# A change to a kernel

A Trainium2 kernel in Tile. Each change is traced through the code before it is run; then its result is given, and at the end why.

## The inputs

The reference program's inputs, by name, type and shape:

~~~text
x: float32 [16, 128, 256]
ctx_512: float32 [16, 128, 128]
itok_BxS2xS_0_7: int32 [16, 128, 128]
L0_attn_W_Q: float32 [16, 256, 64]
L0_attn_b_Q: float32 [16, 64]
L0_attn_W_K: float32 [16, 256, 64]
L0_attn_b_K: float32 [16, 64]
L0_attn_W_V: float32 [16, 256, 64]
L0_attn_b_V: float32 [16, 64]
L0_attn_W_O: float32 [16, 64, 256]
L0_attn_b_O: float32 [256]
L0_xattn_proj_in: float32 [8, 512, 256]
L0_xattn_proj_out: float32 [8, 256, 512]
L0_ffn_router_w: float32 [256, 16]
L0_ffn_wg_r: float32 [16, 256, 64]
L0_ffn_wu_r: float32 [16, 256, 64]
L0_ffn_wd_r: float32 [16, 64, 256]
L0_ffn_wg_s: float32 [2, 256, 128]
L0_ffn_wu_s: float32 [2, 256, 128]
L0_ffn_wd_s: float32 [2, 128, 256]
L1_attn_Wqkv: float32 [256, 768]
L1_attn_Wproj: float32 [256, 256]
L1_attn_bproj: float32 [256]
L1_xattn_Wq: float32 [256, 256]
L1_xattn_bq: float32 [256]
L1_xattn_Wk: float32 [128, 256]
L1_xattn_bk: float32 [256]
L1_xattn_Wv: float32 [128, 256]
L1_xattn_bv: float32 [256]
L1_xattn_Wo: float32 [256, 256]
L1_xattn_bo: float32 [256]
L1_ffn_gate_w: float32 [8, 256]
L1_ffn_gate_b: float32 [8]
L1_ffn_rms_w: float32 [8]
L1_ffn_w1: float32 [8, 256, 512]
L1_ffn_b1: float32 [8, 512]
L1_ffn_w2: float32 [8, 512, 256]
L1_ffn_b2: float32 [8, 256]
~~~

## The kernel

This version passes the check below.

~~~python
from contextlib import ExitStack
import concourse.bass as bass
import concourse.tile as tile
from concourse import mybir
from concourse.masks import make_identity
from concourse._compat import with_exitstack
F32 = mybir.dt.float32
I32 = mybir.dt.int32
AF = mybir.ActivationFunctionType
ALU = mybir.AluOpType
AX = mybir.AxisListType
P = 128
D = 256
KC = D // P
NB = 16
GB = 4
NG = NB // GB
T = GB * P
NH = 16
LAG = 2
EPS = 1e-5
EPS_RMS = 2.0 ** -23
@with_exitstack
def kernel_body(ctx: ExitStack, tc: tile.TileContext, a: dict, out: bass.AP):
    nc = tc.nc
    cp = ctx.enter_context(tc.tile_pool(name="const", bufs=1))
    wp = ctx.enter_context(tc.tile_pool(name="weights", bufs=9))
    xp = ctx.enter_context(tc.tile_pool(name="acts", bufs=5))
    p2 = ctx.enter_context(tc.tile_pool(name="p2", bufs=2))
    p3 = ctx.enter_context(tc.tile_pool(name="p3", bufs=3))
    p4 = ctx.enter_context(tc.tile_pool(name="p4", bufs=4))
    sp = ctx.enter_context(tc.tile_pool(name="small", bufs=4))
    ps = ctx.enter_context(tc.tile_pool(name="psum", bufs=2, space=bass.MemoryType.PSUM))
    def bank(tag):
        return ps.tile([P, T], F32, tag=tag, name=f"ps{tag}")
    def weight(name):
        return wp.tile([P, 2048], F32, tag="w8", name=name)
    def load_x(g):
        x = xp.tile([P, GB, D], F32, tag="x", name="x")
        nc.sync.dma_start(
            out=x, in_=a["x"][g * GB:(g + 1) * GB].rearrange("b p d -> p b d")
        )
        return x
    def load_w(name, *parts):
        w = weight(name)
        views, at = [], 0
        for part in parts:
            p_, r, c = part.shape
            v = w[:, at:at + r * c].rearrange("p (r c) -> p r c", r=r)
            nc.sync.dma_start(out=v, in_=part)
            views.append(v)
            at += r * c
        return views if len(views) > 1 else views[0]
    xs = [load_x(0)]
    wq0 = load_w("wq0", a["L0_attn_W_Q"])
    wk0 = load_w("wk0", a["L0_attn_W_K"])
    wv0 = load_w("wv0", a["L0_attn_W_V"])
    xs += [load_x(g) for g in range(1, NG)]
    wo0 = load_w("wo0", a["L0_attn_W_O"])
    def load_expert0(e):
        return load_w(f"we0_{e}", a["L0_xattn_proj_in"][e], a["L0_xattn_proj_out"][e])
    def load_expert1(e):
        return load_w(f"we1_{e}", a["L1_ffn_w1"][e], a["L1_ffn_w2"][e])
    ident = cp.tile([P, P], F32, tag="ident", name="ident")
    make_identity(nc, ident)
    ones = cp.tile([P, P], F32, tag="ones", name="ones")
    nc.gpsimd.memset(ones, 1.0)
    mhalf = cp.tile([P, GB], F32, tag="mhalf", name="mhalf")
    nc.gpsimd.memset(mhalf, -0.5)
    def keep_where(t, pattern, base, mult, fill):
        nc.gpsimd.affine_select(
            out=t, in_=t, pattern=pattern, compare_op=ALU.is_ge,
            fill=fill, base=base, channel_multiplier=mult,
        )
    def masks(name, fill, width):
        got = []
        for kind, kept, other in (("m", 1.0, 0.0), ("a", 0.0, fill)):
            t = cp.tile([P, P], F32, tag=name + kind, name=name + kind)
            nc.gpsimd.memset(t, kept)
            if width is None:
                keep_where(t, [[-1, P]], 0, 1, other)
            else:
                keep_where(t, [[-1, P]], width, 1, other)
                keep_where(t, [[1, P]], width, -1, other)
            got.append(t)
        return got
    causal = masks("causal", -100000.0, None)
    band = masks("band", -1000000000.0, 8)
    half = cp.tile([P, 2], F32, tag="half", name="half")
    nc.gpsimd.memset(half, 1.0)
    keep_where(half, [[-64, 2]], 0, 1, 0.0)
    keep_where(half, [[64, 2]], 63, -1, 0.0)
    hm = cp.tile([P, 8], F32, tag="hm", name="hm")
    nc.gpsimd.memset(hm, 1.0)
    keep_where(hm, [[-16, 8]], 0, 1, 0.0)
    keep_where(hm, [[16, 8]], 15, -1, 0.0)
    order = cp.tile([P, GB, 16], F32, tag="order", name="order")
    nc.gpsimd.iota(
        order, pattern=[[0, GB], [1, 16]], base=-16, channel_multiplier=0,
        allow_small_or_imprecise_dtypes=True,
    )
    def const(name, shape, src):
        t = cp.tile(shape, F32, tag=name, name=name)
        nc.gpsimd.dma_start(out=t, in_=src)
        return t
    def row(name):
        n = a[name].shape[1]
        return const("r_" + name, [1, n], a[name])
    def spread(name):
        n = a[name].shape[1]
        return const("b_" + name, [P, n], a[name].to_broadcast([P, n]))
    bq0 = const("bq0", [P, 8], a["L0_attn_b_Q"])
    bk0 = const("bk0", [P, 8], a["L0_attn_b_K"])
    bk0h = cp.tile([P, 2, 8], F32, tag="bk0h", name="bk0h")
    for h in range(2):
        nc.vector.tensor_scalar(bk0h[:, h, :], bk0, half[:, h:h + 1], None, ALU.mult)
    bv0 = spread("L0_attn_b_V")
    bo0 = row("L0_attn_b_O")
    ctxs = cp.tile([P, NB, P], F32, tag="ctx", name="ctx")
    nc.gpsimd.dma_start(out=ctxs, in_=a["ctx_512"].rearrange("b k s -> k b s"))
    rw = const("rw", [P, KC, 16], a["L0_ffn_router_w"])
    bp1 = row("L1_attn_bproj")
    bq1 = const("bq1", [P, KC], a["L1_xattn_bq"])
    bk1 = const("bk1", [P, KC], a["L1_xattn_bk"])
    bv1 = spread("L1_xattn_bv")
    bo1 = row("L1_xattn_bo")
    gw = const("gw", [P, KC, 8], a["L1_ffn_gate_w"])
    gb = row("L1_ffn_gate_b")
    rms = spread("L1_ffn_rms_w")
    b1 = const("b1", [P, 32], a["L1_ffn_b1"])
    b2 = const("b2", [8, D], a["L1_ffn_b2"])
    def transposed(x):
        xT = xp.tile([P, KC, T], F32, tag="xT", name="xT")
        for c in range(KC):
            pt = bank("D")
            for b in range(GB):
                nc.tensor.transpose(
                    pt[:, b * P:(b + 1) * P], x[:, b, c * P:(c + 1) * P], ident
                )
            if c == 0:
                nc.vector.tensor_copy(xT[:, c, :], pt)
            else:
                nc.scalar.copy(xT[:, c, :], pt)
        return xT
    class Norm:
        def __init__(self):
            self.r = xp.tile([P, GB, D], F32, tag="x", name="xn")
            self.mv = sp.tile([P, GB, 2], F32, tag="mv", name="mv")
        def add(self, b, x, y, scale=None):
            r = self.r[:, b, :]
            if scale is None:
                nc.vector.tensor_tensor(r, y, x[:, b, :], ALU.add)
            else:
                nc.vector.scalar_tensor_tensor(
                    out=r, in0=y, scalar=scale, in1=x[:, b, :],
                    op0=ALU.mult, op1=ALU.add,
                )
            st = sp.tile([P, 6], F32, tag="st", name="st")
            nc.vector.bn_stats(st, r)
            nc.vector.bn_aggr(self.mv[:, b, :], st)
        def done(self):
            ve = sp.tile([P, GB], F32, tag="ve", name="ve")
            nc.vector.tensor_scalar(ve, self.mv[:, :, 1], EPS, None, ALU.add)
            rstd = sp.tile([P, GB], F32, tag="rstd", name="rstd")
            nc.gpsimd.tensor_tensor(rstd, ve, mhalf, ALU.pow)
            for b in range(GB):
                nc.vector.tensor_scalar(
                    self.r[:, b, :], self.r[:, b, :],
                    self.mv[:, b, 0:1], rstd[:, b:b + 1], ALU.subtract, ALU.mult,
                )
            return self.r
    def project(pt, w, cols, xT):
        for c in range(KC):
            nc.tensor.matmul(
                pt, lhsT=w[:, c, cols], rhs=xT[:, c, :], start=c == 0, stop=c == KC - 1
            )
    def softmax(s, mask):
        if mask is not None:
            sm = p3.tile([P, 4, P], F32, tag="s", name="sm")
            wide = [m.unsqueeze(1).to_broadcast([P, 4, P]) for m in mask]
            nc.vector.tensor_tensor(sm, s, wide[0], ALU.mult)
            nc.gpsimd.tensor_tensor(sm, sm, wide[1], ALU.add)
            s = sm
        nmax = sp.tile([P, 4], F32, tag="nmax", name="nmax")
        nc.vector.tensor_reduce(nmax, s, AX.X, ALU.max, negate=True)
        e = p3.tile([P, 4, P], F32, tag="p", name="e")
        total = sp.tile([P, 4], F32, tag="total", name="total")
        for h in range(4):
            nc.scalar.activation(
                e[:, h, :], s[:, h, :], AF.Exp, bias=nmax[:, h:h + 1],
                accum_out=total[:, h:h + 1],
            )
        inv = sp.tile([P, 4], F32, tag="inv", name="inv")
        nc.vector.reciprocal(inv, total)
        return e, inv
    def attend(z, e, inv, v):
        width = z.shape[2]
        pt = bank("B").rearrange("p (h q) -> p h q", h=4)
        for h in range(4):
            nc.tensor.transpose(pt[:, h, :], e[:, h, :], ident)
        eT = p3.tile([P, 4, P], F32, tag="pt", name="eT")
        nc.scalar.copy(eT, pt)
        n = 4 * width
        pz = bank("D")[:, :n]
        for h in range(4):
            cols = slice(h * width, (h + 1) * width)
            nc.tensor.matmul(pz[:, cols], lhsT=eT[:, h, :], rhs=v[:, cols], start=True, stop=True)
        nc.vector.tensor_tensor(
            z, pz.rearrange("p (h e) -> p h e", h=4),
            inv.unsqueeze(2).to_broadcast([P, 4, width]), ALU.mult,
        )
    def turned(zT, z):
        pt = bank("D")[:, :D].rearrange("p (c q) -> p c q", c=2)
        for c in range(2):
            nc.tensor.transpose(pt[:, c, :], z[:, c * P:(c + 1) * P], ident)
        nc.scalar.copy(zT, pt)
    def pipelined(first, second, units):
        ahead = []
        for u in units:
            ahead.append((u, first(u)))
            if len(ahead) > LAG:
                u0, got = ahead.pop(0)
                second(u0, got)
        for u0, got in ahead:
            second(u0, got)
    def attention0(x, xT):
        norm = Norm()
        qkv = {}
        zT = [None] * 4
        def project_quad(j):
            qT = p2.tile([P, 2, T], F32, tag="qT", name="qT")
            kT = p2.tile([P, 2, 2, T], F32, tag="kT", name="kT")
            v = p2.tile([P, GB, D], F32, tag="v", name="v")
            for i in range(2):
                c = 2 * j + i
                cols = slice(c * P, (c + 1) * P)
                pq = bank("C")
                project(pq, wq0, cols, xT)
                nc.vector.tensor_scalar(
                    qT[:, i, :], pq, bq0[:, c:c + 1], 0.125, ALU.add, ALU.mult
                )
                pk = bank("C")
                project(pk, wk0, cols, xT)
                for h in range(2):
                    nc.scalar.activation(
                        kT[:, i, h, :], pk, AF.Identity,
                        bias=bk0h[:, h, c:c + 1], scale=half[:, h:h + 1],
                    )
            cols = slice(j * D, (j + 1) * D)
            for b in range(0, GB, 2):
                pv = bank("C").rearrange("p (b f) -> p b f", b=2)
                for i in range(2):
                    for c in range(KC):
                        nc.tensor.matmul(
                            pv[:, i, :], lhsT=xT[:, c, (b + i) * P:(b + i + 1) * P],
                            rhs=wv0[:, c, cols], start=c == 0, stop=c == KC - 1,
                        )
                nc.vector.tensor_tensor(
                    v[:, b:b + 2, :], pv,
                    bv0[:, cols].unsqueeze(1).to_broadcast([P, 2, D]), ALU.add,
                )
            qkv[j] = qT, kT, v
        def scores(u):
            j, b = u
            if b == 0:
                project_quad(j)
            qT, kT, _ = qkv[j]
            s = bank("A").rearrange("p (h k) -> p h k", h=4)
            at = slice(b * P, (b + 1) * P)
            for i in range(2):
                nc.tensor.matmul(
                    s[:, 2 * i:2 * i + 2, :], lhsT=qT[:, i, at], rhs=kT[:, i, :, at],
                    start=True, stop=True,
                )
            return softmax(s, causal)
        def values(u, got):
            j, b = u
            z = p2.tile([P, D], F32, tag="z", name="z")
            attend(z.rearrange("p (h e) -> p h e", h=4), *got, qkv[j][2][:, b, :])
            if b == 0:
                zT[j] = p4.tile([P, 2, T], F32, tag="big", name="zT")
            turned(zT[j][:, :, b * P:(b + 1) * P], z)
            if j == 3:
                po = bank("C")[:, :D]
                nc.tensor.matmul(po, lhsT=ones[0:1, :], rhs=bo0, start=True, stop=False)
                for c in range(8):
                    nc.tensor.matmul(
                        po, lhsT=zT[c // 2][:, c % 2, b * P:(b + 1) * P], rhs=wo0[:, c, :],
                        start=False, stop=c == 7,
                    )
                norm.add(b, x, po)
        pipelined(scores, values, [(j, b) for j in range(4) for b in range(GB)])
        return norm.done()
    def attention16(x, qT, kT, v, wo, bo, mask):
        norm = Norm()
        zs = {}
        blocks = {}
        def scores(u):
            b, j = u
            at = slice(b * P, (b + 1) * P)
            if j % 2 == 0:
                kb = p4.tile([P, 8, P], F32, tag="big", name="kb")
                nc.gpsimd.tensor_tensor(
                    kb, kT[:, j // 2, at].unsqueeze(1).to_broadcast([P, 8, P]),
                    hm.unsqueeze(2).to_broadcast([P, 8, P]), ALU.mult,
                )
                blocks[b, j // 2] = kb
            kb = blocks[b, j // 2]
            s = bank("A")
            nc.tensor.matmul(
                s, lhsT=qT[:, j // 2, at],
                rhs=kb[:, (j % 2) * 4:(j % 2) * 4 + 4, :].rearrange("p h k -> p (h k)"),
                start=True, stop=True,
            )
            return softmax(s.rearrange("p (h k) -> p h k", h=4), mask)
        def values(u, got):
            b, j = u
            if j == 0:
                zs[b] = p2.tile([P, D], F32, tag="z", name="z")
            cols = slice(j * 64, (j + 1) * 64)
            attend(zs[b][:, cols].rearrange("p (h e) -> p h e", h=4), *got, v[:, b, cols])
            if j == 3:
                zT = p3.tile([P, 2, P], F32, tag="pt", name="zT16")
                turned(zT, zs[b])
                po = bank("C")[:, :D]
                nc.tensor.matmul(po, lhsT=ones[0:1, :], rhs=bo, start=True, stop=False)
                for c in range(KC):
                    nc.tensor.matmul(
                        po, lhsT=zT[:, c, :], rhs=wo[:, c, :], start=False, stop=c == KC - 1
                    )
                norm.add(b, x, po)
        pipelined(scores, values, [(b, j) for b in range(GB) for j in range(4)])
        return norm.done()
    def queries16(xT, w, bias):
        qT = p2.tile([P, KC, T], F32, tag="qT", name="qT")
        for c in range(KC):
            pq = bank("C")
            project(pq, w, slice(c * P, (c + 1) * P), xT)
            if bias is None:
                nc.vector.tensor_scalar(qT[:, c, :], pq, 0.25, None, ALU.mult)
            else:
                nc.vector.tensor_scalar(
                    qT[:, c, :], pq, bias[:, c:c + 1], 0.25, ALU.add, ALU.mult
                )
        return qT
    def attention1(x, xT):
        wqkv, wo = w_attn1
        qT = queries16(xT, wqkv, None)
        kT = p2.tile([P, KC, T], F32, tag="kT", name="kT")
        for c in range(KC):
            pk = bank("C")
            project(pk, wqkv, slice(D + c * P, D + (c + 1) * P), xT)
            nc.scalar.copy(kT[:, c, :], pk)
        v = p2.tile([P, GB, D], F32, tag="v", name="v")
        for b in range(0, GB, 2):
            pv = bank("C").rearrange("p (b f) -> p b f", b=2)
            for i in range(2):
                for c in range(KC):
                    nc.tensor.matmul(
                        pv[:, i, :], lhsT=xT[:, c, (b + i) * P:(b + i + 1) * P],
                        rhs=wqkv[:, c, 2 * D:3 * D], start=c == 0, stop=c == KC - 1,
                    )
            nc.scalar.copy(v[:, b:b + 2, :], pv)
        return attention16(x, qT, kT, v, wo, bp1, band)
    def cross1(x, xT, g):
        wq, wk, wv, wo = w_cross1
        qT = queries16(xT, wq, bq1)
        pc = bank("D")
        for b in range(GB):
            nc.tensor.transpose(pc[:, b * P:(b + 1) * P], ctxs[:, g * GB + b, :], ident)
        cT = p3.tile([P, T], F32, tag="s", name="cT")
        nc.vector.tensor_copy(cT, pc)
        kT = p2.tile([P, KC, T], F32, tag="kT", name="kT")
        for c in range(KC):
            pk = bank("C")
            nc.tensor.matmul(
                pk, lhsT=wk[:, 0, c * P:(c + 1) * P], rhs=cT, start=True, stop=True
            )
            nc.scalar.activation(kT[:, c, :], pk, AF.Identity, bias=bk1[:, c:c + 1])
        v = p2.tile([P, GB, D], F32, tag="v", name="v")
        for b in range(0, GB, 2):
            pv = bank("C").rearrange("p (b f) -> p b f", b=2)
            for i in range(2):
                nc.tensor.matmul(
                    pv[:, i, :], lhsT=cT[:, (b + i) * P:(b + i + 1) * P], rhs=wv[:, 0, :],
                    start=True, stop=True,
                )
            nc.vector.tensor_tensor(
                v[:, b:b + 2, :], pv, bv1.unsqueeze(1).to_broadcast([P, 2, D]), ALU.add
            )
        return attention16(x, qT, kT, v, wo, bo1, None)
    def accumulate(hidden, down, n, start=None):
        acc = [bank(t)[:, :D] for t in "AABB"]
        if start is not None:
            for b in range(GB):
                start(acc[b])
        held = hidden(0)
        for i in range(n):
            ahead = hidden(i + 1) if i + 1 < n else None
            for b in range(GB):
                nc.tensor.matmul(
                    acc[b], lhsT=held[:, b * P:(b + 1) * P], rhs=down(i),
                    start=i == 0 and start is None, stop=i == n - 1,
                )
            held = ahead
        return acc
    def ensemble0(x, xT, g):
        it = p2.tile([P, GB, P], I32, tag="v", name="it")
        nc.sync.dma_start(
            out=it, in_=a["itok_BxS2xS_0_7"][g * GB:(g + 1) * GB].rearrange("b k s -> k b s")
        )
        cx = ctxs[:, g * GB:(g + 1) * GB, :].rearrange("p b s -> p (b s)")
        gates = {}
        def gate(e):
            chose = p3.tile([P, T], F32, tag="s", name="chose")
            nc.vector.scalar_tensor_tensor(
                out=chose, in0=it.rearrange("p b s -> p (b s)"), scalar=float(e), in1=cx,
                op0=ALU.is_equal, op1=ALU.mult,
            )
            pg = bank("D")
            nc.tensor.matmul(pg, lhsT=ones, rhs=chose, start=True, stop=True)
            gt = p3.tile([P, T], F32, tag="p", name="gt")
            nc.scalar.copy(gt, pg)
            return gt
        def hidden(i):
            e, c = divmod(i, 4)
            if i == 0:
                gates[0] = gate(0)
            if c == 1 and e < 7:
                gates[e + 1] = gate(e + 1)
            ph = bank("C")
            project(ph, w_exp0[e][0], slice(c * P, (c + 1) * P), xT)
            hT = p3.tile([P, T], F32, tag="pt", name="hT")
            nc.vector.scalar_tensor_tensor(
                out=hT, in0=ph, scalar=0.0, in1=gates[e], op0=ALU.max, op1=ALU.mult
            )
            return hT
        acc = accumulate(hidden, lambda i: w_exp0[i // 4][1][:, i % 4, :], 32)
        norm = Norm()
        for b in range(GB):
            norm.add(b, x, acc[b])
        return norm.done()
    def small(tag, n=16):
        return p2.tile([P, GB, n], F32, tag=tag, name=tag)
    def narrow(tag):
        return p2.tile([P, GB], F32, tag=tag, name=tag)
    def wide(t, n):
        return t.unsqueeze(2).to_broadcast([P, GB, n])
    def spreader():
        sel = p4.tile([16, 1024], F32, tag="big", name="sel")
        nc.gpsimd.memset(sel, 1.0)
        keep_where(sel, [[1, 1024]], 0, -64, 0.0)
        keep_where(sel, [[-1, 1024]], 63, 64, 0.0)
        return sel
    def route(xT):
        pl = bank("D")[:, :GB * 16].rearrange("p (b e) -> p b e", b=GB)
        for b in range(GB):
            for c in range(KC):
                nc.tensor.matmul(
                    pl[:, b, :], lhsT=xT[:, c, b * P:(b + 1) * P], rhs=rw[:, c, :],
                    start=c == 0, stop=c == KC - 1,
                )
        nm = narrow("r_nm")
        nc.vector.tensor_reduce(nm, pl, AX.X, ALU.max, negate=True)
        pr = small("r_p")
        nc.vector.tensor_tensor(pr, pl, wide(nm, 16), ALU.add)
        nc.scalar.activation(pr, pr, AF.Exp)
        tot = narrow("r_t")
        nc.vector.tensor_reduce(tot, pr, AX.X, ALU.add)
        nc.vector.reciprocal(tot, tot)
        nc.vector.tensor_tensor(pr, pr, wide(tot, 16), ALU.mult)
        def best(p, k):
            m = narrow(f"r_m{k}")
            nc.vector.tensor_reduce(m, p, AX.X, ALU.max)
            at = small(f"r_at{k}")
            nc.vector.tensor_tensor(at, p, wide(m, 16), ALU.is_equal)
            nc.vector.tensor_tensor(at, at, order, ALU.mult)
            first = narrow(f"r_f{k}")
            nc.vector.tensor_reduce(first, at, AX.X, ALU.min)
            one = small(f"r_o{k}")
            nc.vector.tensor_tensor(one, at, wide(first, 16), ALU.is_equal)
            return m, one
        m1, o1 = best(pr, 1)
        rest = small("r_rest")
        nc.vector.scalar_tensor_tensor(
            out=rest, in0=o1, scalar=-2.0, in1=pr, op0=ALU.mult, op1=ALU.add
        )
        m2, o2 = best(rest, 2)
        den = narrow("r_den")
        nc.vector.tensor_tensor(den, m1, m2, ALU.add)
        nc.vector.tensor_scalar(den, den, 1e-9, None, ALU.add)
        nc.vector.reciprocal(den, den)
        for m, o in ((m1, o1), (m2, o2)):
            nc.vector.tensor_tensor(m, m, den, ALU.mult)
            nc.vector.tensor_tensor(o, o, wide(m, 16), ALU.mult)
        nc.vector.tensor_tensor(o1, o1, o2, ALU.add)
        pt = bank("D")[0:16, :]
        for b in range(GB):
            nc.tensor.transpose(pt[:, b * P:(b + 1) * P], o1[:, b, :], ident)
        comb = p2.tile([16, T], F32, tag="qT", name="comb")
        nc.vector.tensor_copy(comb, pt)
        return comb
    def experts0(x, xT):
        wgr, wur, wdr = w_ffn0
        wgs, wus, wds = w_shared0
        comb = route(xT)
        def hidden(i):
            shared = i < 2
            j = i if shared else i - 2
            cols = slice(j * P, (j + 1) * P)
            pg = bank("C")
            project(pg, wgs if shared else wgr, cols, xT)
            pu = bank("D")
            project(pu, wus if shared else wur, cols, xT)
            sg = p3.tile([P, T], F32, tag="s", name="sg")
            nc.scalar.activation(sg, pg, AF.Silu)
            hT = p3.tile([P, T], F32, tag="pt", name="hT")
            if shared:
                nc.vector.tensor_tensor(hT, sg, pu, ALU.mult)
            else:
                pc = bank("C")
                nc.tensor.matmul(pc, lhsT=sel[:, cols], rhs=comb, start=True, stop=True)
                gu = p3.tile([P, T], F32, tag="p", name="gu")
                nc.vector.tensor_tensor(gu, sg, pu, ALU.mult)
                nc.vector.tensor_tensor(hT, gu, pc, ALU.mult)
            return hT
        acc = accumulate(hidden, lambda i: wds[:, i, :] if i < 2 else wdr[:, i - 2, :], 10)
        norm = Norm()
        for b in range(GB):
            norm.add(b, x, acc[b])
        return norm.done()
    def gate1(xT):
        pl = bank("D")[:, :GB * 8].rearrange("p (b e) -> p b e", b=GB)
        for b in range(GB):
            nc.tensor.matmul(pl[:, b, :], lhsT=ones[0:1, :], rhs=gb, start=True, stop=False)
            for c in range(KC):
                nc.tensor.matmul(
                    pl[:, b, :], lhsT=xT[:, c, b * P:(b + 1) * P], rhs=gw[:, c, :],
                    start=False, stop=c == KC - 1,
                )
        lo = small("g_l", 8)
        nc.vector.tensor_copy(lo, pl)
        sq = small("g_s", 8)
        nc.vector.tensor_tensor(sq, lo, lo, ALU.mult)
        ms = narrow("g_ms")
        nc.vector.tensor_reduce(ms, sq, AX.X, ALU.add)
        nc.vector.tensor_scalar(ms, ms, 0.125, EPS_RMS, ALU.mult, ALU.add)
        rs = narrow("g_rs")
        nc.gpsimd.tensor_tensor(rs, ms, mhalf, ALU.pow)
        nc.vector.tensor_tensor(lo, lo, wide(rs, 8), ALU.mult)
        nc.vector.tensor_tensor(
            lo, lo, rms.unsqueeze(1).to_broadcast([P, GB, 8]), ALU.mult
        )
        nm = narrow("g_nm")
        nc.vector.tensor_reduce(nm, lo, AX.X, ALU.max, negate=True)
        nc.vector.tensor_tensor(lo, lo, wide(nm, 8), ALU.add)
        nc.scalar.activation(lo, lo, AF.Exp, scale=2.0)
        g = narrow("g_g")
        nc.vector.tensor_reduce(g, lo, AX.X, ALU.add)
        nc.vector.reciprocal(g, g)
        den = narrow("g_d")
        nc.vector.tensor_scalar(den, g, 1e-6, None, ALU.add)
        nc.vector.reciprocal(den, den)
        nc.vector.tensor_tensor(g, g, den, ALU.mult)
        return g
    def experts1(x, xT):
        ng = gate1(xT)
        def hidden(i):
            e, c = divmod(i, 4)
            ph = bank("C")
            project(ph, w_exp1[e][0], slice(c * P, (c + 1) * P), xT)
            hT = p3.tile([P, T], F32, tag="pt", name="hT")
            nc.scalar.activation(hT, ph, AF.Gelu, bias=b1[:, i:i + 1])
            return hT
        def biases(acc):
            nc.tensor.matmul(acc, lhsT=ones[0:8, :], rhs=b2, start=True, stop=False)
        acc = accumulate(hidden, lambda i: w_exp1[i // 4][1][:, i % 4, :], 32, biases)
        norm = Norm()
        for b in range(GB):
            norm.add(b, x, acc[b], ng[:, b:b + 1])
        return norm.done()
    def layer(f, xs, xTs, last=False):
        ys, yTs = [], []
        for g in range(NG):
            y = f(xs[g], xTs[g], g)
            ys.append(y)
            if last:
                nc.sync.dma_start(
                    out=out[g * GB:(g + 1) * GB].rearrange("b p d -> p b d"), in_=y
                )
            else:
                yTs.append(transposed(y))
        return ys, yTs
    w_exp0 = [load_expert0(e) for e in range(5)]
    xTs = [transposed(x) for x in xs]
    xs, xTs = layer(lambda x, xT, g: attention0(x, xT), xs, xTs)
    w_exp0 += [load_expert0(e) for e in range(5, 8)]
    w_ffn0 = [load_w("wgr", a["L0_ffn_wg_r"])]
    xs, xTs = layer(ensemble0, xs, xTs)
    w_ffn0 += [load_w("wur", a["L0_ffn_wu_r"]), load_w("wdr", a["L0_ffn_wd_r"])]
    w_shared0 = load_w("ws", a["L0_ffn_wg_s"], a["L0_ffn_wu_s"], a["L0_ffn_wd_s"])
    w_attn1 = load_w("wa1", a["L1_attn_Wqkv"], a["L1_attn_Wproj"])
    w_cross1 = load_w(
        "wx1", a["L1_xattn_Wq"], a["L1_xattn_Wk"], a["L1_xattn_Wv"], a["L1_xattn_Wo"]
    )
    w_exp1 = [load_expert1(e) for e in range(3)]
    sel = spreader()
    xs, xTs = layer(lambda x, xT, g: experts0(x, xT), xs, xTs)
    w_exp1 += [load_expert1(e) for e in range(3, 7)]
    xs, xTs = layer(lambda x, xT, g: attention1(x, xT), xs, xTs)
    w_exp1.append(load_expert1(7))
    xs, xTs = layer(cross1, xs, xTs)
    layer(lambda x, xT, g: experts1(x, xT), xs, xTs, last=True)
def _layouts(inputs):
    import numpy as np
    v = {k: np.asarray(t) for k, t in inputs.items()}
    def chunks(w):
        *lead, k, n = w.shape
        w = w.reshape(*lead, k // P, P, n)
        return np.swapaxes(w, -3, -2)
    def heads(w):
        return np.transpose(w, (1, 0, 2)).reshape(w.shape[1], -1)
    o = {k: v[k] for k in ("x", "ctx_512", "itok_BxS2xS_0_7")}
    for k in ("W_Q", "W_K", "W_V"):
        o[f"L0_attn_{k}"] = chunks(heads(v[f"L0_attn_{k}"]))
    o["L0_attn_W_O"] = chunks(v["L0_attn_W_O"].reshape(-1, D))
    for k in ("b_Q", "b_K"):
        o[f"L0_attn_{k}"] = v[f"L0_attn_{k}"].reshape(8, P).T
    o["L0_attn_b_V"] = v["L0_attn_b_V"].reshape(1, -1)
    o["L0_attn_b_O"] = v["L0_attn_b_O"].reshape(1, -1)
    for k in ("proj_in", "proj_out"):
        o[f"L0_xattn_{k}"] = chunks(np.swapaxes(v[f"L0_xattn_{k}"], 1, 2))
    o["L0_ffn_router_w"] = chunks(v["L0_ffn_router_w"])
    for k in ("wg_r", "wu_r", "wg_s", "wu_s"):
        o[f"L0_ffn_{k}"] = chunks(heads(v[f"L0_ffn_{k}"]))
    for k in ("wd_r", "wd_s"):
        o[f"L0_ffn_{k}"] = chunks(v[f"L0_ffn_{k}"].reshape(-1, D))
    o["L1_attn_Wqkv"] = chunks(v["L1_attn_Wqkv"])
    o["L1_attn_Wproj"] = chunks(v["L1_attn_Wproj"])
    o["L1_attn_bproj"] = v["L1_attn_bproj"].reshape(1, -1)
    for k in ("Wq", "Wk", "Wv"):
        o[f"L1_xattn_{k}"] = chunks(v[f"L1_xattn_{k}"])
    o["L1_xattn_Wo"] = chunks(v["L1_xattn_Wo"])
    for k in ("bq", "bk"):
        o[f"L1_xattn_{k}"] = v[f"L1_xattn_{k}"].reshape(KC, P).T
    for k in ("bv", "bo"):
        o[f"L1_xattn_{k}"] = v[f"L1_xattn_{k}"].reshape(1, -1)
    o["L1_ffn_gate_w"] = chunks(v["L1_ffn_gate_w"].T)
    for k in ("gate_b", "rms_w"):
        o[f"L1_ffn_{k}"] = v[f"L1_ffn_{k}"].reshape(1, -1)
    for k in ("w1", "w2"):
        o[f"L1_ffn_{k}"] = chunks(v[f"L1_ffn_{k}"])
    o["L1_ffn_b1"] = v["L1_ffn_b1"].reshape(32, P).T
    o["L1_ffn_b2"] = v["L1_ffn_b2"]
    return {k: np.ascontiguousarray(t) for k, t in o.items()}
def kernel(**inputs):
    import concourse.bacc as _bacc
    from concourse.bass_utils import run_bass_kernel_spmd as _run
    nc = _bacc.Bacc("TRN2", target_bir_lowering=False, num_devices=1)
    arrays, args = {}, {}
    for name, t in _layouts(inputs).items():
        arrays[f"in_{name}"] = t
        args[name] = nc.dram_tensor(
            f"in_{name}", t.shape, mybir.dt.from_np(t.dtype), kind="ExternalInput"
        ).ap()
    out = nc.dram_tensor("out_0", (NB, P, D), F32, kind="ExternalOutput").ap()
    with tile.TileContext(nc) as tc:
        kernel_body(tc, args, out)
    r = _run(nc, [arrays], core_ids=[0])
    return r.results[0]["out_0"]
~~~

## The check

Each version is built for the chip and then run in the instruction-level simulator with its race detector on. The run must end, and the outputs must be finite and agree with the reference within bounds. A version can fail by a data race, a semaphore race, a deadlock, NaN or inf, wrong values, a read of memory that it has not written, or a refusal by the build. The simulator fills memory that was never written with NaN and refuses most reads of bytes that still belong to an earlier tile. Tile gives a tile its slot at its first write; tiles of one tag take their slots in the order in which the code first writes them, while other ready work may be reordered; a deadlock over slots is found when the kernel is built.

## Change 1, to the kernel above

~~~diff
--- before.py
+++ after.py
@@ -24,25 +24,23 @@
 def kernel_body(ctx: ExitStack, tc: tile.TileContext, a: dict, out: bass.AP):
     nc = tc.nc
     cp = ctx.enter_context(tc.tile_pool(name="const", bufs=1))
-    wp = ctx.enter_context(tc.tile_pool(name="weights", bufs=9))
+    wp = ctx.enter_context(tc.tile_pool(name="weights", bufs=3))
     xp = ctx.enter_context(tc.tile_pool(name="acts", bufs=5))
     p2 = ctx.enter_context(tc.tile_pool(name="p2", bufs=2))
     p3 = ctx.enter_context(tc.tile_pool(name="p3", bufs=3))
-    p4 = ctx.enter_context(tc.tile_pool(name="p4", bufs=4))
+    p4 = ctx.enter_context(tc.tile_pool(name="p4", bufs=3))
     sp = ctx.enter_context(tc.tile_pool(name="small", bufs=4))
     ps = ctx.enter_context(tc.tile_pool(name="psum", bufs=2, space=bass.MemoryType.PSUM))
     def bank(tag):
         return ps.tile([P, T], F32, tag=tag, name=f"ps{tag}")
-    def weight(name):
-        return wp.tile([P, 2048], F32, tag="w8", name=name)
     def load_x(g):
         x = xp.tile([P, GB, D], F32, tag="x", name="x")
         nc.sync.dma_start(
             out=x, in_=a["x"][g * GB:(g + 1) * GB].rearrange("b p d -> p b d")
         )
         return x
-    def load_w(name, *parts):
-        w = weight(name)
+    def load_w(pool, name, *parts):
+        w = pool.tile([P, 2048], F32, tag=pool.name, name=name)
         views, at = [], 0
         for part in parts:
             p_, r, c = part.shape
@@ -51,16 +49,19 @@
             views.append(v)
             at += r * c
         return views if len(views) > 1 else views[0]
+    first = ExitStack()
+    f1 = first.enter_context(tc.tile_pool(name="first1", bufs=4))
+    f2 = first.enter_context(tc.tile_pool(name="first2", bufs=2))
     xs = [load_x(0)]
-    wq0 = load_w("wq0", a["L0_attn_W_Q"])
-    wk0 = load_w("wk0", a["L0_attn_W_K"])
-    wv0 = load_w("wv0", a["L0_attn_W_V"])
+    wq0 = load_w(f1, "wq0", a["L0_attn_W_Q"])
+    wk0 = load_w(f1, "wk0", a["L0_attn_W_K"])
+    wv0 = load_w(f1, "wv0", a["L0_attn_W_V"])
     xs += [load_x(g) for g in range(1, NG)]
-    wo0 = load_w("wo0", a["L0_attn_W_O"])
+    wo0 = load_w(f1, "wo0", a["L0_attn_W_O"])
     def load_expert0(e):
-        return load_w(f"we0_{e}", a["L0_xattn_proj_in"][e], a["L0_xattn_proj_out"][e])
+        return load_w(wp, f"we0_{e}", a["L0_xattn_proj_in"][e], a["L0_xattn_proj_out"][e])
     def load_expert1(e):
-        return load_w(f"we1_{e}", a["L1_ffn_w1"][e], a["L1_ffn_w2"][e])
+        return load_w(wp, f"we1_{e}", a["L1_ffn_w1"][e], a["L1_ffn_w2"][e])
     ident = cp.tile([P, P], F32, tag="ident", name="ident")
     make_identity(nc, ident)
     ones = cp.tile([P, P], F32, tag="ones", name="ones")
@@ -99,22 +100,22 @@
         order, pattern=[[0, GB], [1, 16]], base=-16, channel_multiplier=0,
         allow_small_or_imprecise_dtypes=True,
     )
-    def const(name, shape, src):
-        t = cp.tile(shape, F32, tag=name, name=name)
+    def const(name, shape, src, pool=None):
+        t = (pool or cp).tile(shape, F32, tag=name, name=name)
         nc.gpsimd.dma_start(out=t, in_=src)
         return t
     def row(name):
         n = a[name].shape[1]
         return const("r_" + name, [1, n], a[name])
-    def spread(name):
+    def spread(name, pool=None):
         n = a[name].shape[1]
-        return const("b_" + name, [P, n], a[name].to_broadcast([P, n]))
+        return const("b_" + name, [P, n], a[name].to_broadcast([P, n]), pool)
     bq0 = const("bq0", [P, 8], a["L0_attn_b_Q"])
     bk0 = const("bk0", [P, 8], a["L0_attn_b_K"])
     bk0h = cp.tile([P, 2, 8], F32, tag="bk0h", name="bk0h")
     for h in range(2):
         nc.vector.tensor_scalar(bk0h[:, h, :], bk0, half[:, h:h + 1], None, ALU.mult)
-    bv0 = spread("L0_attn_b_V")
+    bv0 = spread("L0_attn_b_V", first.enter_context(tc.tile_pool(name="first3", bufs=1)))
     bo0 = row("L0_attn_b_O")
     ctxs = cp.tile([P, NB, P], F32, tag="ctx", name="ctx")
     nc.gpsimd.dma_start(out=ctxs, in_=a["ctx_512"].rearrange("b k s -> k b s"))
@@ -132,7 +133,7 @@
     def transposed(x):
         xT = xp.tile([P, KC, T], F32, tag="xT", name="xT")
         for c in range(KC):
-            pt = bank("D")
+            pt = bank("O")
             for b in range(GB):
                 nc.tensor.transpose(
                     pt[:, b * P:(b + 1) * P], x[:, b, c * P:(c + 1) * P], ident
@@ -195,13 +196,13 @@
         return e, inv
     def attend(z, e, inv, v):
         width = z.shape[2]
-        pt = bank("B").rearrange("p (h q) -> p h q", h=4)
+        pt = bank("O").rearrange("p (h q) -> p h q", h=4)
         for h in range(4):
             nc.tensor.transpose(pt[:, h, :], e[:, h, :], ident)
         eT = p3.tile([P, 4, P], F32, tag="pt", name="eT")
         nc.scalar.copy(eT, pt)
         n = 4 * width
-        pz = bank("D")[:, :n]
+        pz = bank("O")[:, :n]
         for h in range(4):
             cols = slice(h * width, (h + 1) * width)
             nc.tensor.matmul(pz[:, cols], lhsT=eT[:, h, :], rhs=v[:, cols], start=True, stop=True)
@@ -210,7 +211,7 @@
             inv.unsqueeze(2).to_broadcast([P, 4, width]), ALU.mult,
         )
     def turned(zT, z):
-        pt = bank("D")[:, :D].rearrange("p (c q) -> p c q", c=2)
+        pt = bank("O")[:, :D].rearrange("p (c q) -> p c q", c=2)
         for c in range(2):
             nc.tensor.transpose(pt[:, c, :], z[:, c * P:(c + 1) * P], ident)
         nc.scalar.copy(zT, pt)
@@ -229,17 +230,17 @@
         zT = [None] * 4
         def project_quad(j):
             qT = p2.tile([P, 2, T], F32, tag="qT", name="qT")
-            kT = p2.tile([P, 2, 2, T], F32, tag="kT", name="kT")
+            kT = f2.tile([P, 2, 2, T], F32, tag="kT", name="kT")
             v = p2.tile([P, GB, D], F32, tag="v", name="v")
             for i in range(2):
                 c = 2 * j + i
                 cols = slice(c * P, (c + 1) * P)
-                pq = bank("C")
+                pq = bank("O")
                 project(pq, wq0, cols, xT)
                 nc.vector.tensor_scalar(
                     qT[:, i, :], pq, bq0[:, c:c + 1], 0.125, ALU.add, ALU.mult
                 )
-                pk = bank("C")
+                pk = bank("O")
                 project(pk, wk0, cols, xT)
                 for h in range(2):
                     nc.scalar.activation(
@@ -248,7 +249,7 @@
                     )
             cols = slice(j * D, (j + 1) * D)
             for b in range(0, GB, 2):
-                pv = bank("C").rearrange("p (b f) -> p b f", b=2)
+                pv = bank("O").rearrange("p (b f) -> p b f", b=2)
                 for i in range(2):
                     for c in range(KC):
                         nc.tensor.matmul(
@@ -265,7 +266,7 @@
             if b == 0:
                 project_quad(j)
             qT, kT, _ = qkv[j]
-            s = bank("A").rearrange("p (h k) -> p h k", h=4)
+            s = bank("S").rearrange("p (h k) -> p h k", h=4)
             at = slice(b * P, (b + 1) * P)
             for i in range(2):
                 nc.tensor.matmul(
@@ -281,7 +282,7 @@
                 zT[j] = p4.tile([P, 2, T], F32, tag="big", name="zT")
             turned(zT[j][:, :, b * P:(b + 1) * P], z)
             if j == 3:
-                po = bank("C")[:, :D]
+                po = bank("O")[:, :D]
                 nc.tensor.matmul(po, lhsT=ones[0:1, :], rhs=bo0, start=True, stop=False)
                 for c in range(8):
                     nc.tensor.matmul(
@@ -306,7 +307,7 @@
                 )
                 blocks[b, j // 2] = kb
             kb = blocks[b, j // 2]
-            s = bank("A")
+            s = bank("S")
             nc.tensor.matmul(
                 s, lhsT=qT[:, j // 2, at],
                 rhs=kb[:, (j % 2) * 4:(j % 2) * 4 + 4, :].rearrange("p h k -> p (h k)"),
@@ -322,7 +323,7 @@
             if j == 3:
                 zT = p3.tile([P, 2, P], F32, tag="pt", name="zT16")
                 turned(zT, zs[b])
-                po = bank("C")[:, :D]
+                po = bank("O")[:, :D]
                 nc.tensor.matmul(po, lhsT=ones[0:1, :], rhs=bo, start=True, stop=False)
                 for c in range(KC):
                     nc.tensor.matmul(
@@ -334,7 +335,7 @@
     def queries16(xT, w, bias):
         qT = p2.tile([P, KC, T], F32, tag="qT", name="qT")
         for c in range(KC):
-            pq = bank("C")
+            pq = bank("O")
             project(pq, w, slice(c * P, (c + 1) * P), xT)
             if bias is None:
                 nc.vector.tensor_scalar(qT[:, c, :], pq, 0.25, None, ALU.mult)
@@ -346,14 +347,14 @@
     def attention1(x, xT):
         wqkv, wo = w_attn1
         qT = queries16(xT, wqkv, None)
-        kT = p2.tile([P, KC, T], F32, tag="kT", name="kT")
+        kT = later["p2"].tile([P, KC, T], F32, tag="kT16", name="kT")
         for c in range(KC):
-            pk = bank("C")
+            pk = bank("O")
             project(pk, wqkv, slice(D + c * P, D + (c + 1) * P), xT)
             nc.scalar.copy(kT[:, c, :], pk)
         v = p2.tile([P, GB, D], F32, tag="v", name="v")
         for b in range(0, GB, 2):
-            pv = bank("C").rearrange("p (b f) -> p b f", b=2)
+            pv = bank("O").rearrange("p (b f) -> p b f", b=2)
             for i in range(2):
                 for c in range(KC):
                     nc.tensor.matmul(
@@ -365,21 +366,21 @@
     def cross1(x, xT, g):
         wq, wk, wv, wo = w_cross1
         qT = queries16(xT, wq, bq1)
-        pc = bank("D")
+        pc = bank("O")
         for b in range(GB):
             nc.tensor.transpose(pc[:, b * P:(b + 1) * P], ctxs[:, g * GB + b, :], ident)
         cT = p3.tile([P, T], F32, tag="s", name="cT")
         nc.vector.tensor_copy(cT, pc)
-        kT = p2.tile([P, KC, T], F32, tag="kT", name="kT")
+        kT = later["p2"].tile([P, KC, T], F32, tag="kT16", name="kT")
         for c in range(KC):
-            pk = bank("C")
+            pk = bank("O")
             nc.tensor.matmul(
                 pk, lhsT=wk[:, 0, c * P:(c + 1) * P], rhs=cT, start=True, stop=True
             )
             nc.scalar.activation(kT[:, c, :], pk, AF.Identity, bias=bk1[:, c:c + 1])
         v = p2.tile([P, GB, D], F32, tag="v", name="v")
         for b in range(0, GB, 2):
-            pv = bank("C").rearrange("p (b f) -> p b f", b=2)
+            pv = bank("O").rearrange("p (b f) -> p b f", b=2)
             for i in range(2):
                 nc.tensor.matmul(
                     pv[:, i, :], lhsT=cT[:, (b + i) * P:(b + i + 1) * P], rhs=wv[:, 0, :],
@@ -390,47 +391,54 @@
             )
         return attention16(x, qT, kT, v, wo, bo1, None)
     def accumulate(hidden, down, n, start=None):
-        acc = [bank(t)[:, :D] for t in "AABB"]
+        sums = [bank("M").rearrange("p (b d) -> p b d", b=2) for _ in range(2)]
+        acc = [sums[b // 2][:, b % 2, :] for b in range(GB)]
         if start is not None:
-            for b in range(GB):
-                start(acc[b])
+            for t in sums:
+                start(t)
         held = hidden(0)
         for i in range(n):
             ahead = hidden(i + 1) if i + 1 < n else None
             for b in range(GB):
-                nc.tensor.matmul(
+                got = nc.tensor.matmul(
                     acc[b], lhsT=held[:, b * P:(b + 1) * P], rhs=down(i),
-                    start=i == 0 and start is None, stop=i == n - 1,
-                )
+                    start=i == 0 and start is None and b % 2 == 0, stop=i == n - 1,
+                    skip_group_check=True,
+                )
+                if i == 0 and start is None:
+                    tc.keep_in_program_order(got)
             held = ahead
         return acc
     def ensemble0(x, xT, g):
-        it = p2.tile([P, GB, P], I32, tag="v", name="it")
+        it = f2.tile([P, GB, P], I32, tag="it", name="it")
         nc.sync.dma_start(
             out=it, in_=a["itok_BxS2xS_0_7"][g * GB:(g + 1) * GB].rearrange("b k s -> k b s")
         )
         cx = ctxs[:, g * GB:(g + 1) * GB, :].rearrange("p b s -> p (b s)")
         gates = {}
+        w_exp0 = {}
         def gate(e):
-            chose = p3.tile([P, T], F32, tag="s", name="chose")
+            chose = f2.tile([P, T], F32, tag="chose", name="chose")
             nc.vector.scalar_tensor_tensor(
                 out=chose, in0=it.rearrange("p b s -> p (b s)"), scalar=float(e), in1=cx,
                 op0=ALU.is_equal, op1=ALU.mult,
             )
-            pg = bank("D")
+            pg = bank("H")
             nc.tensor.matmul(pg, lhsT=ones, rhs=chose, start=True, stop=True)
-            gt = p3.tile([P, T], F32, tag="p", name="gt")
+            gt = f2.tile([P, T], F32, tag="gt", name="gt")
             nc.scalar.copy(gt, pg)
             return gt
         def hidden(i):
             e, c = divmod(i, 4)
+            if c == 0:
+                w_exp0[e] = load_expert0(e)
             if i == 0:
                 gates[0] = gate(0)
             if c == 1 and e < 7:
                 gates[e + 1] = gate(e + 1)
-            ph = bank("C")
+            ph = bank("H")
             project(ph, w_exp0[e][0], slice(c * P, (c + 1) * P), xT)
-            hT = p3.tile([P, T], F32, tag="pt", name="hT")
+            hT = p3.tile([P, T], F32, tag="hT", name="hT")
             nc.vector.scalar_tensor_tensor(
                 out=hT, in0=ph, scalar=0.0, in1=gates[e], op0=ALU.max, op1=ALU.mult
             )
@@ -447,13 +455,13 @@
     def wide(t, n):
         return t.unsqueeze(2).to_broadcast([P, GB, n])
     def spreader():
-        sel = p4.tile([16, 1024], F32, tag="big", name="sel")
+        sel = later["p1"].tile([16, 1024], F32, tag="sel", name="sel")
         nc.gpsimd.memset(sel, 1.0)
         keep_where(sel, [[1, 1024]], 0, -64, 0.0)
         keep_where(sel, [[-1, 1024]], 63, 64, 0.0)
         return sel
     def route(xT):
-        pl = bank("D")[:, :GB * 16].rearrange("p (b e) -> p b e", b=GB)
+        pl = bank("O")[:, :GB * 16].rearrange("p (b e) -> p b e", b=GB)
         for b in range(GB):
             for c in range(KC):
                 nc.tensor.matmul(
@@ -494,10 +502,10 @@
             nc.vector.tensor_tensor(m, m, den, ALU.mult)
             nc.vector.tensor_tensor(o, o, wide(m, 16), ALU.mult)
         nc.vector.tensor_tensor(o1, o1, o2, ALU.add)
-        pt = bank("D")[0:16, :]
+        pt = bank("O")[0:16, :]
         for b in range(GB):
             nc.tensor.transpose(pt[:, b * P:(b + 1) * P], o1[:, b, :], ident)
-        comb = p2.tile([16, T], F32, tag="qT", name="comb")
+        comb = later["p1"].tile([16, T], F32, tag="comb", name="comb")
         nc.vector.tensor_copy(comb, pt)
         return comb
     def experts0(x, xT):
@@ -508,19 +516,19 @@
             shared = i < 2
             j = i if shared else i - 2
             cols = slice(j * P, (j + 1) * P)
-            pg = bank("C")
+            pg = bank("H")
             project(pg, wgs if shared else wgr, cols, xT)
-            pu = bank("D")
+            pu = bank("H")
             project(pu, wus if shared else wur, cols, xT)
-            sg = p3.tile([P, T], F32, tag="s", name="sg")
+            sg = later["p2"].tile([P, T], F32, tag="sg", name="sg")
             nc.scalar.activation(sg, pg, AF.Silu)
-            hT = p3.tile([P, T], F32, tag="pt", name="hT")
+            hT = p3.tile([P, T], F32, tag="hT", name="hT")
             if shared:
                 nc.vector.tensor_tensor(hT, sg, pu, ALU.mult)
             else:
-                pc = bank("C")
+                pc = bank("H")
                 nc.tensor.matmul(pc, lhsT=sel[:, cols], rhs=comb, start=True, stop=True)
-                gu = p3.tile([P, T], F32, tag="p", name="gu")
+                gu = later["p1"].tile([P, T], F32, tag="gu", name="gu")
                 nc.vector.tensor_tensor(gu, sg, pu, ALU.mult)
                 nc.vector.tensor_tensor(hT, gu, pc, ALU.mult)
             return hT
@@ -530,7 +538,7 @@
             norm.add(b, x, acc[b])
         return norm.done()
     def gate1(xT):
-        pl = bank("D")[:, :GB * 8].rearrange("p (b e) -> p b e", b=GB)
+        pl = bank("O")[:, :GB * 8].rearrange("p (b e) -> p b e", b=GB)
         for b in range(GB):
             nc.tensor.matmul(pl[:, b, :], lhsT=ones[0:1, :], rhs=gb, start=True, stop=False)
             for c in range(KC):
@@ -565,52 +573,68 @@
         return g
     def experts1(x, xT):
         ng = gate1(xT)
+        w_exp1 = {}
         def hidden(i):
             e, c = divmod(i, 4)
-            ph = bank("C")
+            if c == 0:
+                w_exp1[e] = load_expert1(e)
+            ph = bank("H")
             project(ph, w_exp1[e][0], slice(c * P, (c + 1) * P), xT)
-            hT = p3.tile([P, T], F32, tag="pt", name="hT")
+            hT = p3.tile([P, T], F32, tag="hT", name="hT")
             nc.scalar.activation(hT, ph, AF.Gelu, bias=b1[:, i:i + 1])
             return hT
         def biases(acc):
-            nc.tensor.matmul(acc, lhsT=ones[0:8, :], rhs=b2, start=True, stop=False)
+            nc.tensor.matmul(
+                acc, lhsT=ones[0:8, :], rhs=b2.unsqueeze(1).to_broadcast([8, 2, D]),
+                start=True, stop=False, skip_group_check=True,
+            )
         acc = accumulate(hidden, lambda i: w_exp1[i // 4][1][:, i % 4, :], 32, biases)
         norm = Norm()
         for b in range(GB):
             norm.add(b, x, acc[b], ng[:, b:b + 1])
         return norm.done()
-    def layer(f, xs, xTs, last=False):
-        ys, yTs = [], []
-        for g in range(NG):
-            y = f(xs[g], xTs[g], g)
-            ys.append(y)
-            if last:
-                nc.sync.dma_start(
-                    out=out[g * GB:(g + 1) * GB].rearrange("b p d -> p b d"), in_=y
-                )
-            else:
-                yTs.append(transposed(y))
-        return ys, yTs
-    w_exp0 = [load_expert0(e) for e in range(5)]
     xTs = [transposed(x) for x in xs]
-    xs, xTs = layer(lambda x, xT, g: attention0(x, xT), xs, xTs)
-    w_exp0 += [load_expert0(e) for e in range(5, 8)]
-    w_ffn0 = [load_w("wgr", a["L0_ffn_wg_r"])]
-    xs, xTs = layer(ensemble0, xs, xTs)
-    w_ffn0 += [load_w("wur", a["L0_ffn_wu_r"]), load_w("wdr", a["L0_ffn_wd_r"])]
-    w_shared0 = load_w("ws", a["L0_ffn_wg_s"], a["L0_ffn_wu_s"], a["L0_ffn_wd_s"])
-    w_attn1 = load_w("wa1", a["L1_attn_Wqkv"], a["L1_attn_Wproj"])
+    later = {}
+    def run(layer, g, last=False):
+        y = layer(xs[g], xTs[g], g)
+        if last:
+            nc.sync.dma_start(
+                out=out[g * GB:(g + 1) * GB].rearrange("b p d -> p b d"), in_=y
+            )
+        else:
+            xs[g], xTs[g] = y, transposed(y)
+    def a0(x, xT, g):
+        return attention0(x, xT)
+    def f0(x, xT, g):
+        return experts0(x, xT)
+    def a1(x, xT, g):
+        return attention1(x, xT)
+    def e1(x, xT, g):
+        return experts1(x, xT)
+    for g in range(NG):
+        run(a0, g)
+    for g in range(NG):
+        run(ensemble0, g)
+    first.close()
+    later["p1"] = ctx.enter_context(tc.tile_pool(name="later1", bufs=1))
+    later["p2"] = ctx.enter_context(tc.tile_pool(name="later2", bufs=2))
+    f4 = ctx.enter_context(tc.tile_pool(name="later4", bufs=4))
+    w_ffn0 = [
+        load_w(f4, n, a[f"L0_ffn_{n}"]) for n in ("wg_r", "wu_r", "wd_r")
+    ]
+    w_shared0 = load_w(f4, "ws", a["L0_ffn_wg_s"], a["L0_ffn_wu_s"], a["L0_ffn_wd_s"])
+    f5 = ctx.enter_context(tc.tile_pool(name="later5", bufs=2))
+    w_attn1 = load_w(f5, "wa1", a["L1_attn_Wqkv"], a["L1_attn_Wproj"])
     w_cross1 = load_w(
-        "wx1", a["L1_xattn_Wq"], a["L1_xattn_Wk"], a["L1_xattn_Wv"], a["L1_xattn_Wo"]
+        f5, "wx1", a["L1_xattn_Wq"], a["L1_xattn_Wk"], a["L1_xattn_Wv"], a["L1_xattn_Wo"]
     )
-    w_exp1 = [load_expert1(e) for e in range(3)]
     sel = spreader()
-    xs, xTs = layer(lambda x, xT, g: experts0(x, xT), xs, xTs)
-    w_exp1 += [load_expert1(e) for e in range(3, 7)]
-    xs, xTs = layer(lambda x, xT, g: attention1(x, xT), xs, xTs)
-    w_exp1.append(load_expert1(7))
-    xs, xTs = layer(cross1, xs, xTs)
-    layer(lambda x, xT, g: experts1(x, xT), xs, xTs, last=True)
+    order_of = [
+        (f0, 0), (f0, 1), (a1, 0), (f0, 2), (a1, 1), (f0, 3), (cross1, 0), (a1, 2),
+        (cross1, 1), (e1, 0), (a1, 3), (cross1, 2), (e1, 1), (cross1, 3), (e1, 2), (e1, 3),
+    ]
+    for layer, g in order_of:
+        run(layer, g, layer is e1)
 def _layouts(inputs):
     import numpy as np
     v = {k: np.asarray(t) for k, t in inputs.items()}
~~~

### Trace

1. The hunks, in order.
 - `weights` bufs 9→3 and `p4` bufs 4→3. `p4` has one tag, `big`.
 - `load_w` takes a pool and uses tag `pool.name`.
 - `first` stack: `first1` (4 slots, wq0..wo0), `first2` (2 slots), `first3` (bv0).
 - `const` and `spread` take an optional pool.
 - PSUM tags A/B/C/D become O/S/H/M.
 - attention0's `kT` moves to f2; the 16-head `kT` becomes `kT16` in `later["p2"]`.
 - `accumulate` packs two [P,256] sums into one M bank, with `start` on even b only, `skip_group_check` and `keep_in_program_order`.
 - ensemble0 moves `it`, `chose`, `gt` to f2, adds tag `hT`, and loads experts inside `hidden`; experts1 also loads there.
 - experts0: `sel`, `comb`, `gu` in `later1`; `sg` in `later2`. `biases` writes a whole M bank.
 - `layer` becomes `run`; `first.close()`, later pools, and the list `order_of`.

2. PSUM count: tags O, S, M, H, each `bufs=2`, each [P,512] fp32 = 2 KiB = one bank. That is 4×2 = 8 banks, the number the Trainium skill gives per partition. It fits exactly.

3. Does packing two sums in one M bank lose a partial sum? At i=0, b=0 has start True and b=1 start False; b=2 has True in the second bank and b=3 False. The Trainium skill says a first-flag matmul clears the written bits of the whole 2 KiB bank on the quadrants written, and an unflagged one overwrites where the bit is clear. So b=1 finds clear bits in columns 256–511 and overwrites; from i=1 both add. This needs b=0 ahead of b=1, which `tc.keep_in_program_order(got)` asks for at i=0. In experts1, `start(t)` covers all 512 columns with b2 broadcast as [8,2,D], and every later matmul overlaps those bytes, so it follows. Numerically sound.

4. Can H starve in experts0? A routed trip writes `pg`, `pu`, `pc`, three tiles on two slots. `pc` needs `pg`'s slot, and `pg`'s only reader is `Silu` into `sg`, which does not depend on `pc`. The next `pg` needs `pu` freed by `gu`, and `gu` does not depend on it. The chain moves.

5. Weights on three slots in ensemble0: `hidden(4)` loads expert 1 while `down(3)` still reads expert 0. Two are live, a third may prefetch, and expert 3 takes expert 0's slot after `down(3)`. The lambda reads the local `w_exp0` after `hidden` filled it: `held` for i came from `hidden(i)`, so entry i//4 exists. Closed.

6. Group order in `order_of`: g0 f0, a1, cross1, e1; g1 the same; g2 f0, a1, cross1, e1; g3 f0, a1, cross1, e1. Each `run` replaces `xs[g]` and `xTs[g]` except the last. Tag `x` has five slots: four live and one for the new norm, whose completion frees the old x. Tag `xT` works likewise.

7. Does `big` on three slots suffice? Its users are `kb` in attention16 and `zT` in attention0 (`sel` has left).
 - attention16 first: `kb` is made at j=0 and j=2; each dies after two score matmuls. Three are plenty.
 - attention0: `zT = [None] * 4`, and `values` has `if b == 0: zT[j] = p4.tile([P, 2, T], F32, tag="big", name="zT")`. Units run j outer, b inner, g=0 first.
 - Trip (0,0): `turned` writes zT[0], slot 0. Trip (1,0): zT[1], slot 1. Trip (2,0): zT[2], slot 2. Each fills its remaining columns at b=1..3.
 - Trip (3,0): `turned(zT[3]...)` is the first write of zT[3] and needs a fourth slot.

8. Which read would free slot 0, and can it run early? The only readers of zT are under `if j == 3`: `lhsT=zT[c // 2][:, c % 2, b * P:(b + 1) * P]` for c in 0..7, accumulated into `po`. For b=0, c=0,1 read zT[0], c=2,3 zT[1], c=4,5 zT[2], c=6,7 zT[3].
 - zT[0] is released only after all its accessors, the last being the c=1 matmul of unit (3,3).
 - That unit's `po` uses tag O with two slots. Could the scheduler run the c=0..5 matmuls of all four b before any c=6? The four `po` tiles need four O slots, and each is freed only by `norm.add`, which needs c=7 and so zT[3]. Two O slots cannot carry four open sums. Tiles of one tag are also first written in code order, and the O tile for `turned` of unit (3,0) comes before every `po`.
 - So zT[3]'s first write waits for zT[0], zT[1] or zT[2]; their release waits for `po` of b=1..3; those wait for O slots held by earlier O tiles waiting on zT[3]. It is a cycle.

9. Does another group or pool relieve it? `big` has no other slot source, and the cycle forms in the first attention0 call, before any other layer runs. Before the change, four slots matched four zT tiles.

10. Space, in bytes per partition with 32-byte tile rounding. Pools open throughout: const 17312, weights 24576, acts 40960, p2 22784, p3 24576, p4 12288, small 896; sum 143392. First phase adds 32768+28672+4096 = 65536, giving 208928. Later phase adds 8192+12288+32768+16384 = 69632, giving 213024, against about 208 KiB (212992). Without rounding the small tiles the later total is 212200. This is a margin either side of zero, so a refusal for space is possible, not certain; the passing code sums to 210976.

11. Weighing. The packed M banks are closed by step 3 and H by step 4. Two items remain: a marginal space total in the later phase, and a cycle over `big` in the first attention0 call that holds on every schedule. The cycle is certain and lies in the earliest layer. The forecast is a deadlock over slots, found when the kernel is built.

Verdict before the run: it deadlocks (chance of passing: 3 in 100).

### Result

The version was refused by the build.

~~~text
ValueError: Not enough space for pool "later5" with 16 kb per partition, max_allocated=0 in MemoryType.SB. There was 15.8125 kb per partition left
  Pool allocated at kernel.py:626
  line 692, in kernel: kernel_body(tc, args, out)
~~~

## Trying a fix

Step 10 found this: "later5" asks 16384 bytes where 15.8125 kb, 16192 bytes, remain, so its 213024 total is 192 too many. Steps 7 and 8 hold for the still hidden cycle. Phase-bound tiles should leave the always-open pools, giving `zT` four slots only while `first` is open.

~~~diff
--- before.py
+++ after.py
@@ -29,5 +29,4 @@
     p2 = ctx.enter_context(tc.tile_pool(name="p2", bufs=2))
     p3 = ctx.enter_context(tc.tile_pool(name="p3", bufs=3))
-    p4 = ctx.enter_context(tc.tile_pool(name="p4", bufs=3))
     sp = ctx.enter_context(tc.tile_pool(name="small", bufs=4))
     ps = ctx.enter_context(tc.tile_pool(name="psum", bufs=2, space=bass.MemoryType.PSUM))
@@ -53,4 +52,5 @@
     f1 = first.enter_context(tc.tile_pool(name="first1", bufs=4))
     f2 = first.enter_context(tc.tile_pool(name="first2", bufs=2))
+    p4 = first.enter_context(tc.tile_pool(name="p4", bufs=4))
     xs = [load_x(0)]
     wq0 = load_w(f1, "wq0", a["L0_attn_W_Q"])
@@ -301,5 +301,5 @@
             at = slice(b * P, (b + 1) * P)
             if j % 2 == 0:
-                kb = p4.tile([P, 8, P], F32, tag="big", name="kb")
+                kb = later["p2"].tile([P, 8, P], F32, tag="kb", name="kb")
                 nc.gpsimd.tensor_tensor(
                     kb, kT[:, j // 2, at].unsqueeze(1).to_broadcast([P, 8, P]),
@@ -450,7 +450,7 @@
         return norm.done()
     def small(tag, n=16):
-        return p2.tile([P, GB, n], F32, tag=tag, name=tag)
+        return later["p2"].tile([P, GB, n], F32, tag=tag, name=tag)
     def narrow(tag):
-        return p2.tile([P, GB], F32, tag=tag, name=tag)
+        return later["p2"].tile([P, GB], F32, tag=tag, name=tag)
     def wide(t, n):
         return t.unsqueeze(2).to_broadcast([P, GB, n])
~~~

The message implies 212832 usable bytes. The first phase now totals 208672 and the later one 208928, so both fit. Four `zT` tiles get four slots. `kb` has two, enough because each serves two score matmuls before the next is written. The small tiles keep two slots and are used only after `first.close()`. The remaining risk is a fault past allocation: reuse of the closed pools' bytes, or the packed M banks. Chance of passing: 87 in 100.

The patched version passed the check.

The passing run confirms that the pools fit in both phases and that nothing else in the version fails the check; it was not run on a chip. The patch cures the fault for the check. It gives up one of three `kb` slots, and the shared `big` tag. This run tested the four `zT` slots and the moved small tiles together, so it proves neither hunk alone.

## Why change 1 failed

Rule, from the message: a pool must fit in what the open pools leave on each partition, so every phase has its own total, and pools that stay open count in all of them. The implied limit is 160 bytes below the Trainium skill's approximate 208 KiB; what takes them is not printed. Before the change one set of pools served every layer, and its sum fitted.

A second rule, for the cycle of steps 7 and 8: a tag with fewer slots than it has tiles live at once in code order deadlocks where the reads that would free a slot cannot run before the next tile's first write. `p4` with `bufs=4` protected the four `zT` tiles before the change. Restoring that fourth slot in an always-open pool would have added 4096 bytes to both phases, which puts the first phase over the limit as well, at 213024. It could not be restored there without freeing space elsewhere.

On a chip. The build refuses this version, so no program exists and nothing reaches a chip.

The trace in hindsight. Step 10 had the right total, already 32 above its own limit of 212992, then weakened it with "Without rounding the small tiles the later total is 212200" and called refusal merely "possible". Tile pads SBUF tiles to 32 bytes per partition, which removes that alternative.

Step 11 ranked the slot cycle first because it lies in "the earliest layer". That is execution order. The message's frame is `kernel_body(tc, args, out)`, whereas scheduling happens on leaving the TileContext, so the space refusal comes first.

The cycle of steps 7 and 8 was never reached, since the build stopped earlier. On the printed code it looks sound, and the patched version, whose `p4` has `bufs=4` and serves `zT` alone, does not have it. No run shows the cycle itself.

To carry over. When a change splits SBUF into pools for successive phases, add each phase's open pools in bytes with the documented tile padding, and treat a total above the limit as a refusal. Rank it ahead of a slot deadlock when pool allocation fails inside the kernel body and scheduling comes only afterwards.
